# A change to a kernel

A Trainium2 kernel in Tile. Each change is traced through the code before it is run; then its result is given, and at the end why.

## The inputs

The reference program's inputs, by name, type and shape:

~~~text
x: float32 [16, 64, 256]
ctx_1024: float32 [16, 1601, 256]
L0_xattn_Wq: float32 [256, 256]
L0_xattn_bq: float32 [256]
L0_xattn_Wk: float32 [256, 256]
L0_xattn_bk: float32 [256]
L0_xattn_Wv: float32 [256, 256]
L0_xattn_bv: float32 [256]
L0_xattn_Wo: float32 [256, 256]
L0_xattn_bo: float32 [256]
L0_attn_weight_q: float32 [256, 256]
L0_attn_weight_k: float32 [256, 256]
L0_attn_weight_v: float32 [256, 256]
L0_attn_theta: float32 [256]
L0_ffn_in_proj_w: float32 [768, 256]
L0_ffn_in_proj_b: float32 [768]
L0_ffn_out_proj_w: float32 [256, 256]
L0_ffn_out_proj_b: float32 [256]
L0_ffn_ln1_g: float32 [256]
L0_ffn_ln1_b: float32 [256]
L0_ffn_ln2_g: float32 [256]
L0_ffn_ln2_b: float32 [256]
L0_ffn_wg: float32 [256, 8]
L0_ffn_w1: float32 [8, 256, 1024]
L0_ffn_b1: float32 [8, 1024]
L0_ffn_w2: float32 [8, 1024, 256]
L0_ffn_b2: float32 [8, 256]
L1_xattn_norm_w: float32 [256]
L1_xattn_norm_b: float32 [256]
L1_xattn_norm1_w: float32 [256]
L1_xattn_norm1_b: float32 [256]
L1_xattn_Wq: float32 [256, 256]
L1_xattn_bq: float32 [256]
L1_xattn_Wk: float32 [256, 256]
L1_xattn_bk: float32 [256]
L1_xattn_Wv: float32 [256, 256]
L1_xattn_bv: float32 [256]
L1_xattn_Wo: float32 [256, 256]
L1_xattn_bo: float32 [256]
L1_attn_input_weights: float32 [256, 256]
L1_attn_xis: float32 [256]
L1_attn_proj_matrix: float32 [256, 256]
L1_ffn_q_node_w: float32 [15, 256]
L1_ffn_q_node_b: float32 [15]
L1_ffn_q_w1: float32 [16, 256, 64]
L1_ffn_q_b1: float32 [16, 64]
L1_ffn_q_w2: float32 [16, 64, 256]
L1_ffn_q_b2: float32 [16, 256]
L1_ffn_k_node_w: float32 [15, 256]
L1_ffn_k_node_b: float32 [15]
L1_ffn_k_w1: float32 [16, 256, 64]
L1_ffn_k_b1: float32 [16, 64]
L1_ffn_k_w2: float32 [16, 64, 256]
L1_ffn_k_b2: float32 [16, 256]
L1_ffn_v_node_w: float32 [15, 256]
L1_ffn_v_node_b: float32 [15]
L1_ffn_v_w1: float32 [16, 256, 64]
L1_ffn_v_b1: float32 [16, 64]
L1_ffn_v_w2: float32 [16, 64, 256]
L1_ffn_v_b2: float32 [16, 256]
~~~

## The kernel

This version passes the check below. Parts that the changes do not touch are left out, as marked.

~~~python
import math
from contextlib import ExitStack
import concourse.bass as bass
import concourse.tile as tile
from concourse import mybir
from concourse._compat import with_exitstack
from concourse.masks import make_identity
F32 = mybir.dt.float32
I32 = mybir.dt.int32
AF = mybir.ActivationFunctionType
ALU = mybir.AluOpType
AX = mybir.AxisListType
PSUM = bass.MemoryType.PSUM
P = 128
D = 256
B = 16
NQ = 64
NT = B * NQ
NB = NT // P
S = 1601
NC = 13
TAIL = S - 12 * P
SCH = [(0, 512), (512, 512), (1024, 512), (1536, S - 1536)]
PARTS = [(0, 4, 4 * P), (4, 3, 3 * P), (7, 3, 3 * P), (10, 3, S - 10 * P)]
# ... lines 25 to 31 stand in the diff
VALUE_STEPS = (2, 1, 1, 2, 2, 2, 2, 1)
NEG = -3.0e38
MASKED = -1.0e30
EPS = 1e-5
GAMMA = 0.96875
TOP_K = 32
# ... lines 38 to 43 stand in the diff
COLS = {}
_at = 0
for _name, _n in (
    ("L0_xattn_bq", 2), ("L0_xattn_bk", 2), ("L0_xattn_bv", 2),
# ... lines 48 to 55 left out
ROWS = ("L0_xattn_bo", "mha_bv", "mha_bo", "ln1_g", "ln1_b", "ln2_g", "ln2_b",
        "L1_bq", "L1_bv", "L1_bo", "xis")
NODES = 15
NROWS = len(ROWS) * D + 3 * NODES
@with_exitstack
def perceiver_kernel(
    ctx: ExitStack,
    tc: tile.TileContext,
    x_in: bass.AP,
    mem: bass.AP,
    cols_in: bass.AP,
    rows_in: bass.AP,
    w_x0: bass.AP,
    w_ret: bass.AP,
    w_mha: bass.AP,
    w_gate: bass.AP,
    moe_w1: bass.AP,
    moe_w2: bass.AP,
    moe_b2: bass.AP,
    w_x1: bass.AP,
    w_rf: bass.AP,
    node_wT: bass.AP,
    fff_w1: bass.AP,
    fff_w2: bass.AP,
    fff_b2: bass.AP,
    out: bass.AP,
):
    nc = tc.nc
    const = ctx.enter_context(tc.tile_pool(name="const", bufs=1))
    small = ctx.enter_context(tc.tile_pool(name="small", bufs=3))
    def load_square(pool, src, n, name):
        t = pool.tile([P, n, 2, D], F32, name=name, tag=name)
        nc.gpsimd.dma_start(
            out=t.rearrange("p n c o -> p (n c) o"),
            in_=src.rearrange("(m p) o -> p m o", p=P),
        )
        return t
    X = const.tile([P, NB, D], F32, name="X")
# ... lines 94 to 99 left out
    rows = const.tile([P, NROWS], F32, name="rows")
    def col(name, i):
        at, n = COLS[name]
        assert i < n
        return cols[:, at + i : at + i + 1]
    def row(name):
        at = ROWS.index(name) * D
        return rows[:, at : at + D]
# ... lines 108 to 115 left out
    nc.scalar.activation(small.tile([P, 1], F32, name="root"), eps, AF.Sqrt)
# ... lines 117 to 123 left out
    def moments(src, k0, n, scale=1.0, bias=eps):
        st = small.tile([P, NB, 6], F32, name="ln_st", tag="ln_st")
        mv = small.tile([P, NB, 2], F32, name="ln_mv", tag="ln_mv")
# ... lines 127 to 129 left out
        rstd = small.tile([P, NB], F32, name="ln_rstd", tag="ln_rstd")
# ... lines 131 to 134 left out
    def layernorm(dst, src, scale=1.0, bias=eps, halves=HALVES, shared=False):
        for k0, n in halves:
            mv, rstd = moments(src, k0, n, scale, bias)
            if shared:
                off = small.tile([P, NB], F32, name="ln_off", tag="ln_off")
# ... lines 140 to 142 left out
            for k in range(n):
                if shared and k % 2:
                    nc.scalar.activation(
                        dst[:, k0 + k, :], src[:, k0 + k, :], AF.Identity,
                        bias=off[:, k : k + 1], scale=rstd[:, k : k + 1],
# ... lines 148 to 153 left out
    def transposed(src, pool, write, halves=(0, 1)):
# ... lines 155 to 168 left out
    def project_T(pool, w, src, write, halves=(0, 1)):
# ... lines 170 to 208 left out
    order = {mybir.EngineType.PE, mybir.EngineType.DVE, mybir.EngineType.Activation}
    with ExitStack() as ph:
# ... lines 211 to 213 left out
        work = ph.enter_context(tc.tile_pool(name="x0_work", bufs=2))
# ... lines 215 to 220 left out
        xnT = act.tile([P, 2, NT], F32, name="xnT", tag="b")
# ... lines 222 to 224 left out
        def normed_half(half):
            xn = act.tile([P, NB // 2, D], F32, name="xn", tag=f"a{half}")
            k0, n = HALVES[half]
            mv, rstd = moments(X, k0, n)
# ... lines 229 to 266 left out
                    pt = ps_m.tile([P, 512], F32, name="pt", tag="mm")
# ... lines 268 to 275 left out
        def scored_part(k, memTs, sco, c):
# ... lines 277 to 289 left out
            nc.scalar.activation(
                sco[:, n0 : n0 + n], sc[:, 0:n], AF.Identity, bias=qbk[:, k : k + 1],
                scale=1.0 / 16.0,
# ... lines 293 to 328 left out
                pt = ps_m.tile([P, 512], F32, name="pt", tag="mm")
# ... lines 330 to 392 left out
        with tc.manual_schedule(engines=order):
            xn = normed_half(0)
            turned_half(0, xn, (nc.scalar.copy, nc.vector.tensor_copy))
            xn = normed_half(1)
            nc.scalar.activation(small.tile([P, 1], F32, name="power"), eps, AF.Exp)
            queries(0)
            turned_half(1, xn, (nc.vector.tensor_copy, nc.vector.tensor_copy))
# ... lines 400 to 402 left out
            nc.sync.dma_start(out=rows, in_=rows_in.partition_broadcast(P))
            mems[1] = pair(1)
            last = iter(())
            nc.gpsimd.tensor_tensor(
                X, X, row("L0_xattn_bo").unsqueeze(1).to_broadcast([P, NB, D]), ALU.add
            )
            for k in range(NB):
                chosen = []
                choice = choose(sco, chosen)
                next(last, None)
                next(choice)
# ... lines 414 to 416 left out
                next(choice)
                next(last, None)
                next(choice)
                def between():
                    next(last, None)
                def behind():
                    next(choice, None)
# ... lines 424 to 427 left out
                else:
# ... lines 429 to 432 left out
                    outputs(0, lambda k, ps: nc.scalar.copy(taken[:, k : k + 2, :], ps))
                    nc.gpsimd.tensor_tensor(X[:, 0:4, :], X[:, 0:4, :], taken, ALU.add)
                last = gather(k, mems.pop(k), *chosen)
            for _ in last:
# ... lines 437 to 444 left out
    early = ExitStack()
    ps_early = early.enter_context(
        tc.tile_pool(name="x1_ps_e", bufs=2, space=PSUM, reuse_waits="tile")
# ... lines 448 to 468 stand in the diff
        mv = small.tile([P, NC, 2], F32, name="m_mv", tag="m_mv")
        nc.gpsimd.memset(mv[:, 12, :], 1.0)
        for c in range(NC):
            m = chunk(c)
            nc.vector.bn_stats(out=st[0:m, c, :], in_=mt[0:m, c, :])
            nc.vector.bn_aggr(out=mv[0:m, c, :], in_=st[0:m, c, :])
            yield
        rstd, nmean = inverse_root(mv[:, :, 1], mv[:, :, 0], NC, "m")
        for c in range(NC):
            m = chunk(c)
            nc.gpsimd.tensor_scalar(
                mt[0:m, c, :], mt[0:m, c, :], nmean[0:m, c : c + 1], rstd[0:m, c : c + 1],
# ... lines 481 to 483 left out
    def turned_mem(mt, mT, pool):
        for part, dc in TURN_STEPS:
            c0, nch, n = PARTS[part]
            pt = pool.tile([P, 512], F32, name="pt", tag="mm")
# ... lines 488 to 494 left out
            nc.scalar.activation(
                mT[:, dc, c0 * P : c0 * P + n], pt[:, 0:n], AF.Identity,
                bias=col("L1_norm_b", dc), scale=col("L1_norm_w", dc),
# ... lines 498 to 501 left out
    def keys(mT, kT, pool):
        for part, oc in KEY_STEPS:
            c0, _, n = PARTS[part]
# ... lines 505 to 515 left out
            nc.scalar.activation(
                kT[:, oc, n0 : n0 + n], ps[:, 0:n], AF.Identity, bias=col("L1_bk", oc)
            )
            yield
    def values(mT, v, pool, copy):
        c0 = 0
        for n in VALUE_STEPS:
# ... lines 523 to 535 left out
            copy(v[0:m, c0 : c0 + n, :], ps[0:m, 0:n, :])
# ... lines 537 to 545 left out
    def fetch(b):
        mems[b] = load_mem(memp, b)
        return normalise(mems[b])
    def run(steps):
        for _ in steps:
            pass
    for i in range(2):
        kvs_of[i] = x1.enter_context(tc.tile_pool(name=f"x1_kv{i}", bufs=1, reuse_waits="tile"))
    with ExitStack() as ph:
# ... lines 555 to 564 left out
        nc.scalar.activation(decay, diff, AF.Exp, scale=math.log(GAMMA))
# ... lines 566 to 593 left out
        xn = act.tile([P, NB, D], F32, name="xn")
        xnT = act.tile([P, 2, NT], F32, name="xnT")
# ... lines 596 to 640 left out
    with ExitStack() as ph:
        wp = ph.enter_context(tc.tile_pool(name="ff_w", bufs=1, reuse_waits="tile"))
        keep = ph.enter_context(tc.tile_pool(name="ff_keep", bufs=1, reuse_waits="tile"))
        dram = ph.enter_context(
            tc.tile_pool(name="ff_dram", bufs=1, space=bass.MemoryType.DRAM)
# ... lines 646 to 661 left out
        with ExitStack() as sub:
            act = sub.enter_context(tc.tile_pool(name="mha_act", bufs=1, reuse_waits="tile"))
            work = sub.enter_context(tc.tile_pool(name="mha_work", bufs=2, reuse_waits="tile"))
            wp = sub.enter_context(
                tc.tile_pool(name="mha_w", bufs=1, side="right", reuse_waits="tile")
            )
            w = load_square(wp, w_mha, 4, "w_mha")
            ps_e, ps_o = (
                sub.enter_context(
                    tc.tile_pool(name=name, bufs=2, space=PSUM, reuse_waits="tile")
# ... lines 672 to 674 left out
            same = act.tile([P, 8, 16], F32, name="same")
# ... lines 676 to 702 left out
            for gg in range(NB // 2):
                aTs = []
                for par, pool in ((0, ps_e), (1, ps_o)):
# ... lines 706 to 726 left out
                    rs = small.tile([P, 4], F32, name="rs", tag="rs")
# ... lines 728 to 731 left out
                    pt = ps_m.tile([P, 4, P], F32, name="pt", tag="mm")
# ... lines 733 to 758 left out
        def scaled(dst, src, g, then, halves=HALVES):
            for k0, n in halves:
                mv, rstd = moments(src, k0, n)
# ... lines 762 to 777 left out
        with ExitStack() as sub:
            act = sub.enter_context(tc.tile_pool(name="moe_act", bufs=1, reuse_waits="tile"))
            work = sub.enter_context(tc.tile_pool(name="moe_work", bufs=2, reuse_waits="tile"))
            ew = sub.enter_context(tc.tile_pool(name="moe_ew", bufs=2, reuse_waits="tile"))
            ps_x = sub.enter_context(
                tc.tile_pool(name="moe_ps", bufs=4, space=PSUM, reuse_waits="tile")
            )
            def load_expert(e):
# ... lines 786 to 789 left out
                b2 = ew.tile([1, D], F32, name="b2", tag="b2")
# ... lines 791 to 803 left out
            before = act.tile([P, P], F32, name="before")
# ... lines 805 to 812 left out
            mx, first, loc, slot, fits, base = (
# ... lines 814 to 818 left out
            sent = []
            for h in range(2):
# ... lines 821 to 875 left out
                for k in range(k0, k0 + n):
                    sent.append(nc.gpsimd.indirect_dma_start(
                        out=disp,
                        out_offset=bass.IndirectOffsetOnAxis(ap=to_row[:, k : k + 1], axis=0),
# ... lines 880 to 883 left out
                if h == 0:
                    nc.vector.reduce_sum(
                        out=carry[:, 0, :], in_=mask[:, ks, :].rearrange("p k e -> p e k"),
                        axis=AX.X,
# ... lines 888 to 894 left out
            for queue, (e0, n) in zip((nc.sync, nc.sync), HALVES):
# ... lines 896 to 899 left out
                for one in sent:
                    tc.add_manual_dep(
# ... lines 902 to 905 left out
                        reason="rows of disp",
# ... lines 907 to 910 left out
            for e in range(NE):
                w1, w2, b2 = experts.pop(e) if e in experts else load_expert(e)
# ... lines 913 to 940 left out
        ps_m = x1.enter_context(
            tc.tile_pool(
                name="x1_ps_m", bufs=4, space=PSUM, side="right", reuse_waits="tile"
            )
        )
        act = x1.enter_context(
            tc.tile_pool(name="x1_act", bufs=1, side="right", reuse_waits="tile")
# ... lines 948 to 966 left out
        def turned_queries(half):
            def write(c, half, ps):
                nc.scalar.activation(
                    qnT[:, c, half * 512 : (half + 1) * 512], ps, AF.Identity,
                    bias=col("L1_norm_b", c), scale=col("L1_norm_w", c),
# ... lines 972 to 989 left out
        def returned(k, mv, dst):
            back = qn[:, k, :]
            nc.gpsimd.indirect_dma_start(
                out=back, out_offset=None, in_=done,
                in_offset=bass.IndirectOffsetOnAxis(ap=from_row[:, k : k + 1], axis=0),
# ... lines 995 to 1011 left out
        def root(mv, scale, bias):
            rstd = small.tile([P, 4], F32, name="b_rstd", tag="b_rstd", bufs=2)
# ... lines 1014 to 1017 left out
        with tc.manual_schedule(engines=order):
            for k in range(4):
                returned(k, mvs[0][:, k, :], xa[:, k, :])
            rstd = root(mvs[0], 1.0, eps)
            for k in range(4):
                summed(k, xa[:, k, :], rstd[:, k : k + 1], mvs[1][:, k, :])
            rstd = root(mvs[1], 1.0 + EPS, eps2)
            off = small.tile([P, 4], F32, name="b_off", tag="b_off", bufs=1)
# ... lines 1026 to 1028 left out
            for k in range(4):
                if k % 2:
                    nc.scalar.activation(
                        qn[:, k, :], X[:, k, :], AF.Identity,
                        bias=off[:, k : k + 1], scale=rstd[:, k : k + 1],
# ... lines 1034 to 1047 left out
        ps = ps_m.tile([P, 2, D], F32, name="ps_n", tag="mm")
# ... lines 1049 to 1060 left out
    def second_half():
        rs, _ = inverse_root(mvs[2][:, :, 1], mvs[2][:, :, 0], 4, "c")
        mv = mvs[0]
# ... lines 1064 to 1068 left out
        rs, off = inverse_root(mv[:, :, 1], mv[:, :, 0], 4, "c", 1.0 + EPS, EPS * EPS)
# ... lines 1070 to 1085 left out
    slots_in, slots_out = (
# ... lines 1087 to 1095 left out
    home = {}
# ... lines 1097 to 1114 left out
    def first_homes():
        for name in "AC":
            t = memp.tile([P, NC, D], F32, name="memt", tag="memt")
            home[name] = t.rearrange("p c d -> p (c d)")
        home["M"] = new_mT().rearrange("p c s -> p (c s)")
        nc.sync.dma_start(
            out=home["A"][:, 2048:3072].rearrange("p (m o) -> p m o", o=D),
            in_=w_rf.rearrange("(m p) o -> p m o", p=P),
        )
        misc = home["C"][:, 3072:3328]
# ... lines 1125 to 1128 left out
        load_fff(0, home["A"], home["M"])
# ... lines 1130 to 1137 left out
        before = misc[:, 122:250]
# ... lines 1139 to 1143 left out
        for at, base in ((896, 0), (944, -1)):
# ... lines 1145 to 1172 left out
        for f in range(3):
            at = COLS["qkv"[f] + "_b1"][0]
            for s in range(2):
                nc.sync.dma_start(
                    out=home["M"][16 * f + s : 16 * (f + 1) : 2, 3072:3136],
                    in_=cols_in[s * 64 : (s + 1) * 64, at : at + 8].rearrange("h m -> m h"),
                )
    def misc_of(name):
        misc = home["C"][:, 3072:3328]
        if name == "nodes":
            return misc[:, 0:90].rearrange("p (c n) -> p c n", c=2)
# ... lines 1184 to 1192 stand in the diff
        return home["M"][:, 2048:3072] if i == 3 else home["V1"][:, 0:1024]
    def by_tokens(place):
# ... lines 1195 to 1201 stand in the diff
            nc.vector.bn_stats(out=st[:, k, :], in_=src[:, k, :])
# ... lines 1203 to 1214 stand in the diff
            pt = ps_m.tile([P, 512], F32, name="pt4", tag="mm")
            for j in range(4):
                nc.tensor.transpose(
                    pt[:, j * P : (j + 1) * P], src[:, j, c * P : (c + 1) * P], ident
# ... lines 1219 to 1229 left out
                        start=(dc == 0),
                        stop=(dc == 1),
                    )
            write(k, ps)
    def after_attention(h):
        k0 = h * 4
        Xh = X[:, k0 : k0 + 4, :]
        b0, b1, b2, b3 = (block_of(i) for i in ((0, 1, 2, 3) if h == 0 else (1, 2, 3, 4)))
        wrf = home["A"][:, 2048:3072].rearrange("p (n c o) -> p n c o", n=2, c=2)
        iwT, gT = wrf[:, 0, :, :], wrf[:, 1, :, :]
        nab = home["A"][:, 3072:3328]
        wfT = spare_rows[:, 0:512].rearrange("p (c o) -> p c o", c=2)
        oh, on, onT = by_tokens(b0), by_tokens(b1), by_features(b2)
        nc.sync.dma_start(
            out=oh,
# ... lines 1245 to 1248 left out
        def rates(dst, src, sq, n):
            for rc in range(2):
                rcs = slice(rc * P, (rc + 1) * P)
                pf = ps_m.tile([P, 512], F32, name="pf", tag="mm")
                for dc in range(2):
                    nc.tensor.matmul(
                        pf[:, 0:n], lhsT=gT[:, dc, rcs], rhs=src[:, dc, :],
                        start=(dc == 0), stop=False,
                    )
                for dc in range(2):
                    nc.tensor.matmul(
                        pf[:, 0:n], lhsT=nab[:, rcs], rhs=sq[:, dc, :],
                        start=False, stop=(dc == 1),
                    )
                nc.scalar.activation(dst[:, rc, :], pf[:, 0:n], AF.Exp, bias=col("xis", rc))
                yield
        if h == 0:
            nc.gpsimd.tensor_tensor(
                gT, gT, row("xis").unsqueeze(1).to_broadcast([P, 2, D]), ALU.mult
            )
            nc.gpsimd.tensor_tensor(nab, row("xis"), row("xis"), ALU.mult)
            nc.gpsimd.tensor_scalar(nab, nab, -0.5, None, ALU.mult)
# ... lines 1271 to 1317 stand in the diff
            for dc in range(2):
                nc.tensor.matmul(
                    ps[:, k, :],
                    lhsT=xnT[:, dc, k * P : (k + 1) * P],
# ... lines 1322 to 1328 left out
        at = spare_rows[:, at0 + 180 : at0 + 360].rearrange("p (k n) -> p k n", n=NODES)
        cur = spare_rows[:, at0 + 360 : at0 + 372]
        bit = spare_rows[:, at0 + 372 : at0 + 384]
        nc.vector.tensor_tensor(
            way.rearrange("p (k f) n -> p k (f n)", f=3), ps,
            rows[:, len(ROWS) * D :].unsqueeze(1).to_broadcast([P, 4, n3]), ALU.add,
# ... lines 1335 to 1339 left out
        for _ in range(3):
            nc.vector.tensor_tensor(
                at, misc_of("node").unsqueeze(1).to_broadcast(wide),
                cur.unsqueeze(2).to_broadcast(wide), ALU.is_equal,
            )
            nc.vector.tensor_tensor(at, at, way, ALU.mult)
            nc.vector.reduce_sum(out=bit, in_=at, axis=AX.X)
            nc.vector.tensor_scalar(cur, cur, 2.0, 1.0, ALU.mult, ALU.add)
            nc.vector.tensor_tensor(cur, cur, bit, ALU.add)
# ... lines 1349 to 1355 stand in the diff
        parts = part.rearrange("p (i l) -> p i l", l=LEAVES)
        by_block = [P, 4, 48]
        upto, under, of_net, nos, steps = (
            spare_rows[0:48, a:b]
            for a, b in ((896, 944), (944, 992), (992, 995), (995, 1003), (1003, 1010))
        )
        free = spare_rows[:, 1024 + h * 384 + 180 : 1024 + h * 384 + 360]
        rank, slot, far = (free[:, a : a + 12] for a in (0, 12, 24))
        nc.vector.tensor_tensor(
            oh, misc_of("leaf").unsqueeze(1).to_broadcast([P, 12, LEAVES]),
            leaf.unsqueeze(2).to_broadcast([P, 12, LEAVES]), ALU.is_equal,
# ... lines 1367 to 1374 left out
        nc.tensor.matmul(pr, lhsT=misc_of("before"), rhs=oh4, start=True, stop=False)
        for k in range(1, 4):
            nc.tensor.matmul(
                pr[:, k:4, :], lhsT=ones,
                rhs=oh4[:, k - 1 : k, :].to_broadcast([P, 4 - k, 48]),
# ... lines 1380 to 1382 left out
        n7, over = free[0:48, 36:43], free[0:48, 43:44]
        nc.vector.tensor_tensor(n7, steps, pn[0:48, 0:1].to_broadcast([48, 7]), ALU.is_lt)
        nc.vector.reduce_sum(out=over, in_=n7, axis=AX.X)
# ... lines 1386 to 1388 left out
        nc.tensor.matmul(
            pf, lhsT=over.to_broadcast([48, P]), rhs=under, start=True, stop=True
        )
        nc.vector.tensor_tensor(part.rearrange("p (k n) -> p k n", k=4), oh4, pr, ALU.mult)
        nc.vector.reduce_sum(out=rank, in_=parts, axis=AX.X)
        yield
        ends = free[0:48, 44:52]
        nc.vector.tensor_tensor(ends, nos, pe[0:48, 0:1].to_broadcast([48, 8]), ALU.is_ge)
        first = free[0:48, 148:149]
        nc.vector.tensor_tensor(first, pe[0:48, 0:1], over, ALU.subtract)
        has = free[0:48, 149:157]
        nc.vector.tensor_tensor(has, nos, first.to_broadcast([48, 8]), ALU.is_ge)
        nc.vector.tensor_tensor(has, has, ends, ALU.subtract)
        ends3 = part[0:48, 0:24].rearrange("p (f n) -> p f n", f=3)
        nc.vector.tensor_tensor(
            ends3, ends.unsqueeze(1).to_broadcast([48, 3, 8]),
            of_net.unsqueeze(2).to_broadcast([48, 3, 8]), ALU.mult,
        )
        has3 = free[0:48, 52:76].rearrange("p (f n) -> p f n", f=3)
        nc.vector.tensor_tensor(
            has3, has.unsqueeze(1).to_broadcast([48, 3, 8]),
            of_net.unsqueeze(2).to_broadcast([48, 3, 8]), ALU.mult,
        )
        pl = ps_m.tile([P, 24], F32, name="ps_c5", tag="mm")
        nc.tensor.matmul(
            pl[0:1, :], lhsT=ones[0:48, 0:1], rhs=ends3, start=True, stop=True
        )
        nc.vector.tensor_tensor(
            part.rearrange("p (k n) -> p k n", k=4), oh4,
            pf.unsqueeze(1).to_broadcast(by_block), ALU.mult,
        )
        nc.vector.reduce_sum(out=far, in_=parts, axis=AX.X)
        nc.vector.tensor_tensor(far, far, leaf, ALU.subtract)
        nc.vector.tensor_scalar(far, far, 15.0, 64.0, ALU.add, ALU.mult)
        nc.vector.scalar_tensor_tensor(far, rank, 64.0, far, ALU.is_ge, ALU.mult)
        nc.vector.scalar_tensor_tensor(slot, leaf, 64.0, rank, ALU.mult, ALU.add)
# ... lines 1425 to 1442 stand in the diff
        nc.vector.tensor_copy(over_leaf[h], ends24)
        pb = ps_m.tile([P, 24], F32, name="ps_c6", tag="mm")
        for side in range(2):
            nc.tensor.matmul(
# ... lines 1447 to 1452 stand in the diff
    with ExitStack() as ph:
        work = ph.enter_context(tc.tile_pool(name="x1_work", bufs=2, reuse_waits="tile"))
        ps_s = ph.enter_context(
            tc.tile_pool(name="x1_ps_s", bufs=1, space=PSUM, reuse_waits="tile")
        )
        def score(b, oc, part, kT):
            c0, nch, n = PARTS[part]
            scs = [ps_s.tile([P, 512], F32, name=f"sc{j}", tag=f"sc{j}") for j in range(4)]
            for j in range(4):
                rs = slice(32 * j, 32 * j + 32)
                nc.tensor.matmul(
                    scs[j][:, 0:n],
                    lhsT=qh[rs, oc, b, :, :],
                    rhs=kT[rs, oc, c0 * P : c0 * P + n],
# ... lines 1467 to 1470 left out
        def negmax(j, oc, part, sc, nmax):
            n = PARTS[part][2]
            nm = nmax[:, oc * 4 + j, part : part + 1]
            nc.vector.reduce_max(out=nm, in_=sc[:, 0:n], axis=AX.X, negate=True)
            return nm
        def exponent(j, oc, part, sc, nm, tot):
            n = PARTS[part][2]
            blk = oc * 4 + j
            aj = work.tile([P, 512], F32, name="a", tag=f"a{j}", bufs=2)
            nc.scalar.activation(
                aj[:, 0:n], sc[:, 0:n], AF.Exp, bias=nm, accum_out=tot[:, blk, part : part + 1]
            )
            return aj
        def turn_over(part, a, then):
            c0, nch, n = PARTS[part]
            aTs = []
            for c in range(nch):
                m = chunk(c0 + c)
                pt = ps_m.tile([P, 512], F32, name="pt", tag="mm")
# ... lines 1490 to 1494 left out
                if c == 1:
                    nc.scalar.copy(aT[0:m, :], pt[0:m, :])
# ... lines 1497 to 1499 left out
                aTs.append(aT)
            return aTs
        def weigh(oc, part, aTs, v, pos):
            c0, nch, n = PARTS[part]
# ... lines 1504 to 1515 left out
            nc.scalar.copy(pos[:, part, oc, :], po)
        def collect(b, pos, nmax, tot, places):
# ... lines 1518 to 1527 left out
                both = work.tile([P, 2, 8, 16], F32, name="both", tag="both", bufs=1)
# ... lines 1529 to 1536 left out
            for a0 in range(0, NPART, 2):
# ... lines 1538 to 1543 left out
                for h in range(2):
                    sl = slice(h * NQ, (h + 1) * NQ)
# ... lines 1546 to 1554 left out
            for h in range(2):
                sl = slice(h * NQ, (h + 1) * NQ)
# ... lines 1557 to 1571 left out
        with tc.manual_schedule(engines=order):
            for u in range(len(units) + 1):
# ... lines 1574 to 1577 left out
                if now is not None and now[1:] == (0, 0):
# ... lines 1579 to 1595 left out
                    if b == B - 2:
                        first_homes()
                        late = after_attention(0)
# ... lines 1599 to 1601 left out
                if now == (B - 1, 0, 1):
                    kT0, v0 = new_kv(0)
                    home["K0"] = kT0.rearrange("p c s -> p (c s)")
                    home["V0"] = v0.rearrange("p c d -> p (c d)")
                    load_fff(1, None, home["K0"])
                    load_fff(2, home["V0"], None)
                if now is not None:
                    b, part, oc = now
                    kT, _, _, nmax, tot = state[b]
                    scs = score(b, oc, part, kT)
                next(made_k, None)
                new, nms = [], []
                if now is not None:
                    for j in range(4):
                        nms.append(negmax(j, oc, part, scs[j], nmax))
                def weights(j):
                    if now is not None:
                        new.append(exponent(j, oc, part, scs[j], nms[j], tot))
                weights(0)
                next(made_k, None)
# ... lines 1622 to 1627 left out
                next(made_v, None)
                if u % 8 in (1, 2, 3):
                    next(joining, None)
                for _ in range(NORM_STEPS[u % 8]):
                    next(norms, None)
                if u % 8 == 7:
                    run(norms)
                next(turns, None)
                if u < 8:
                    for _ in range(FRONT_STEPS[u]):
                        next(front)
                for _ in range(LATE_STEPS.get(u - 8 * (B - 2), 0)):
                    next(late)
                if u > 0:
                    last = units[u - 1]
                    _, v, last_pos, last_nmax, last_tot = state[last[0]]
                    weigh(last[2], last[1], aTs, v, last_pos)
                next(made_v, None)
# ... lines 1646 to 1652 left out
    with ExitStack() as ph:
        work = ph.enter_context(tc.tile_pool(name="ft_work", bufs=2, reuse_waits="tile"))
        ps_f = ph.enter_context(tc.tile_pool(name="ft_ps", bufs=4, space=PSUM, reuse_waits="tile"))
        kT1, v1 = new_kv(1)
        home["K1"] = kT1.rearrange("p c s -> p (c s)")
        home["V1"] = v1.rearrange("p c d -> p (c d)")
        load_fff(2, None, home["K1"])
        places = [by_tokens(home[name][:, 2048:3072]) for name in ("M2", "K0", "V0", "K1")]
# ... lines 1661 to 1664 left out
        )
        amid = work.tile([P, 768], F32, name="amid", bufs=1)
        sm = amid[:, 0:256].rearrange("p (k t) -> p k t", t=NQ)
        aT = amid[:, 256:768].rearrange("p (k t) -> p k t", t=P)
        probs = w_x[:, 2, :, :].rearrange("p c o -> p (c o)").rearrange("p (k t) -> p k t", t=P)
        v = home["V1"][:, 1024:3072].rearrange("p (k d) -> p k d", d=D)
        back_of = (
# ... lines 1672 to 1679 stand in the diff
                in_=slots_in[h][f][c * 512 : (c + 1) * 512, :].rearrange("(m p) d -> p m d", p=P),
            ).ins
            for one in scattered[h, f]:
                tc.add_manual_dep(
                    read, one.name,
                    mybir.DependencyInfo(mybir.DependencyClass.Sync, mybir.DependencyReason.DATA),
                    reason="rows of slots_in",
                )
            y = filled[h, f, c] = places[(h + 3 * f + c) % 4]
            if c < 2:
                biases = fff_b2[f].rearrange("(m s) o -> s m o", s=2)
                for side in range(2):
                    nc.sync.dma_start(
# ... lines 1693 to 1699 stand in the diff
                skip_runtime_bounds_check_because="a count of at most 16, cut to 15",
            )
            first = fff_w1[f].rearrange("(c p) (l h) -> p c l h", p=P, h=WIDTH)
            second = fff_w2[f].rearrange("(l h) o -> l h o", h=WIDTH)
            at = (h + f) % 2
            for i in range(8):
                one = bass.ds(numbers[i], 1)
                sl = slice(i % 2 * 64, (i % 2 + 1) * 64)
                nc.sync.dma_start(
                    out=dealt1[at][:, i, :].rearrange("p (c h) -> p c h", c=2),
                    in_=first[:, :, one, :].rearrange("p c l h -> p c (l h)"),
                )
                nc.sync.dma_start(
# ... lines 1713 to 1721 stand in the diff
            xsT = work.tile([P, 2, 512], F32, name="xsT", tag="xsT")
            for dc in range(2):
                pt = ps_f.tile([P, 512], F32, name="pt4", tag="mm")
                for j in range(4):
# ... lines 1726 to 1732 stand in the diff
                for dc in range(2):
                    for side in range(2):
                        i = j * 2 + side
                        at = (c * 8 + i) * WIDTH
                        nc.tensor.matmul(
                            ps[side * 64 : (side + 1) * 64, j, :],
# ... lines 1739 to 1742 left out
                            rhs=xsT[:, dc, i * 64 : (i + 1) * 64],
# ... lines 1744 to 1746 left out
            hT = row(("L1_bq", "L1_bv")[(f + c) % 2]).rearrange("p (j t) -> p j t", j=4)
            if c < 2:
                for j in range(4):
                    nc.scalar.activation(
                        hT[:, j, :], ps[:, j, :], AF.Relu, bias=col("qkv"[f] + "_b1", c * 4 + j)
                    )
            else:
                b1 = over_b1[h][:, f * 8 : (f + 1) * 8].rearrange("p (j s) -> p j s", s=2)
                for side in range(2):
                    sl = slice(side * 64, (side + 1) * 64)
                    nc.vector.tensor_tensor(
                        hT[sl, :, :], ps[sl, :, :],
                        b1[sl, :, side : side + 1].to_broadcast([64, 4, 64]), ALU.add,
                    )
                nc.scalar.activation(hT, hT, AF.Relu)
            yield
            y = filled.pop((h, f, c))
# ... lines 1764 to 1769 stand in the diff
                            ps[sl, j - j0, :],
                            lhsT=hT[sl, j, :],
                            rhs=(
# ... lines 1773 to 1783 stand in the diff
            )
            yield
        def back(h, f):
            for k in range(4):
                nc.gpsimd.indirect_dma_start(
                    out=back_of[f][:, k, :] if f < 2 else v[:, h * 4 + k, :], out_offset=None,
                    in_=slots_out[h][f],
                    in_offset=bass.IndirectOffsetOnAxis(
                        ap=to_rows[h][:, 3 * k + f : 3 * k + f + 1], axis=0
                    ),
                )
        def turned_back(h, f):
            turned_half(back_of[f], lambda c, pt: nc.scalar.copy(
                (qT, kT)[f][:, c, h * 512 : (h + 1) * 512], pt
            ))
        def attended(h):
            k0 = h * 4
            ps = ps_f.tile([P, 4, NQ], F32, name="ps_s", tag="mm")
            for j in range(4):
                for hh in range(2):
                    t0 = (k0 + j) * P + hh * NQ
                    for oc in range(2):
                        nc.tensor.matmul(
                            ps[hh * NQ : (hh + 1) * NQ, j, :],
                            lhsT=qT[:, oc, t0 : t0 + NQ],
                            rhs=kT[:, oc, t0 : t0 + NQ],
                            start=(oc == 0),
                            stop=(oc == 1),
                        )
            mx = small.tile([P, 4], F32, name="mx4", tag="mx4")
            nc.vector.reduce_max(out=mx, in_=ps, axis=AX.X)
            nc.vector.tensor_tensor(
                sm, ps, mx.unsqueeze(2).to_broadcast([P, 4, NQ]), ALU.subtract
            )
            yield
            for hh in range(2):
                hs = slice(hh * NQ, (hh + 1) * NQ)
                nc.scalar.activation(probs[hs, :, hs], sm[hs, :, :], AF.Exp, scale=1.0 / 16.0)
            rs = small.tile([P, 4], F32, name="rs4", tag="rs4")
            nc.vector.reduce_sum(out=rs, in_=probs, axis=AX.X)
            nc.vector.reciprocal(rs, rs)
            yield
            pt = ps_f.tile([P, 4, P], F32, name="pt", tag="mm")
            for j in range(4):
                nc.tensor.transpose(pt[:, j, :], probs[:, j, :], ident)
            nc.vector.tensor_copy(aT, pt)
            yield
            y = places[h + 1]
            for j in range(4):
                k = k0 + j
                ps = ps_f.tile([P, D], F32, name="ps_f", tag="mm")
                nc.tensor.matmul(ps, lhsT=aT[:, j, :], rhs=v[:, k, :], start=True, stop=True)
                nc.vector.scalar_tensor_tensor(
                    y[:, j, :], ps, rs[:, j : j + 1], X[:, k, :], ALU.mult, ALU.add
                )
# ... lines 1839 to 1871 stand in the diff
        return np.reshape(v, (-1, P)).T
    in_b = i["L0_ffn_in_proj_b"]
    vectors = {
        "L0_xattn_bq": i["L0_xattn_bq"], "L0_xattn_bk": i["L0_xattn_bk"],
# ... lines 1876 to 1883 left out
    broadcast = {
# ... lines 1885 to 1887 left out
        "L1_bq": i["L1_xattn_bq"], "L1_bv": i["L1_xattn_bv"], "L1_bo": i["L1_xattn_bo"],
# ... lines 1889 to 1891 left out
    return {
        "x": np.reshape(i["x"], (NT, D)),
        "mem": i["ctx_1024"],
        "cols": np.concatenate([by_partition(vectors[n]) for n in COLS], axis=1),
        "rows": np.concatenate(
# ... lines 1897 to 1915 left out
        "node_wT": np.concatenate([i[f"L1_ffn_{f}_node_w"].T for f in "qkv"], axis=1),
# ... lines 1917 to 1920 left out
        "fff_b2": np.stack([i[f"L1_ffn_{f}_b2"] for f in "qkv"]),
    }
def kernel(**inputs):
    import numpy as np
    import concourse.bacc as bacc
    from concourse.bass_utils import run_bass_kernel_spmd
    nc = bacc.Bacc("TRN2", target_bir_lowering=False, num_devices=1)
    arrays, args = {}, []
    for name, a in _laid_out({k: np.asarray(v) for k, v in inputs.items()}).items():
        a = np.ascontiguousarray(a)
        arrays[f"in_{name}_dram"] = a
        args.append(
            nc.dram_tensor(
# ... lines 1934 to 1936 left out
    args.append(nc.dram_tensor("out_0_dram", (NT, D), F32, kind="ExternalOutput").ap())
# ... lines 1938 to 1941 left out
~~~

## The check

Each version is built for the chip and then run in the instruction-level simulator with its race detector on. The run must end, and the outputs must be finite and agree with the reference within bounds. A version can fail by a data race, a semaphore race, a deadlock, NaN or inf, wrong values, a read of memory that it has not written, or a refusal by the build. The simulator fills memory that was never written with NaN and refuses most reads of bytes that still belong to an earlier tile. Tile gives a tile its slot at its first write; tiles of one tag take their slots in the order in which the code first writes them, while other ready work may be reordered; a deadlock over slots is found when the kernel is built.

## Change 1, to the kernel above

~~~diff
--- before.py
+++ after.py
@@ -25,7 +25,7 @@
 NPART = len(PARTS)
 KEY_STEPS = ((1, 0), (3, 0), (3, 1), (1, 1), (2, 0), (2, 1), (0, 0), (0, 1))
 TURN_STEPS = ((1, 0), (1, 1), (3, 0), (3, 1), (2, 0), (2, 1), (0, 0), (0, 1))
-LATE_STEPS = {0: 3, 1: 2, 2: 1, 3: 3, 5: 1, 6: 2, 7: 3, 9: 1, 10: 2, 11: 3, 12: 1, 13: 2}
+LATE_STEPS = {0: 2, 1: 2, 2: 1, 3: 1, 4: 1, 5: 2, 7: 1, 8: 1, 9: 1, 10: 1, 11: 2, 13: 1, 14: 1, 15: 2}
 NORM_STEPS = (0, 2, 0, 1, 4, 4, 5, 0)
 FRONT_STEPS = (1, 1, 1, 0, 1, 2, 1, 1)
 BEHIND = 2000
@@ -38,6 +38,7 @@
 NE = 8
 CAP = NT // NE
 FF = 1024
+FILL = (0, 0, 1, 5, 0, 0, 0, 1, 1, 5, 0, 0, 1, 1, 1, 1, 1, 1)
 WIDTH = 64
 LEAVES = 16
 NSLOT = LEAVES * 64 + 8 * 64
@@ -448,21 +449,22 @@
     )
     w_x = load_square(wp, w_x1, 4, "w_x")
     wq, wk, wv, wo = (w_x[:, i, :, :] for i in range(4))
-    def inverse_root(variance, mean, n, tag, scale=1.0, bias=EPS):
+    def inverse_root(variance, mean, n, tag, scale=1.0, bias=EPS, engine=None):
+        engine = engine or nc.gpsimd
         var = small.tile([P, n], F32, name=f"{tag}_var", tag=f"{tag}_var", bufs=2)
-        nc.gpsimd.tensor_scalar(var, variance, scale, bias, ALU.mult, ALU.add)
+        engine.tensor_scalar(var, variance, scale, bias, ALU.mult, ALU.add)
         rstd = small.tile([P, n], F32, name=f"{tag}_rstd", tag=f"{tag}_rstd", bufs=2)
-        nc.gpsimd.tensor_scalar(
+        engine.tensor_scalar(
             rstd.bitcast(I32), var.bitcast(I32), -0.5, float(0x5F3759DF), ALU.mult, ALU.add
         )
         sq = small.tile([P, n], F32, name=f"{tag}_sq", tag=f"{tag}_sq", bufs=2)
         for _ in range(3):
-            nc.gpsimd.tensor_tensor(sq, rstd, rstd, ALU.mult)
-            nc.gpsimd.tensor_tensor(sq, sq, var, ALU.mult)
-            nc.gpsimd.tensor_scalar(sq, sq, -0.5, 1.5, ALU.mult, ALU.add)
-            nc.gpsimd.tensor_tensor(rstd, rstd, sq, ALU.mult)
+            engine.tensor_tensor(sq, rstd, rstd, ALU.mult)
+            engine.tensor_tensor(sq, sq, var, ALU.mult)
+            engine.tensor_scalar(sq, sq, -0.5, 1.5, ALU.mult, ALU.add)
+            engine.tensor_tensor(rstd, rstd, sq, ALU.mult)
         nmean = small.tile([P, n], F32, name=f"{tag}_nmean", tag=f"{tag}_nmean", bufs=2)
-        nc.gpsimd.tensor_scalar(nmean, mean, -1.0, None, ALU.mult)
+        engine.tensor_scalar(nmean, mean, -1.0, None, ALU.mult)
         return rstd, nmean
     def normalise(mt):
         st = small.tile([P, NC, 6], F32, name="m_st", tag="m_st")
@@ -1184,9 +1186,6 @@
         return {
             "node": misc[:, 90:105], "leaf": misc[:, 106:122], "before": misc[:, 122:250],
         }[name]
-    def pause(n):
-        for _ in range(n):
-            yield
     def block_of(i):
         if i < 3:
             return home["C"][:, i * 1024 : (i + 1) * 1024]
@@ -1195,7 +1194,7 @@
         return place.rearrange("p (k d) -> p k d", d=D)
     def by_features(place):
         return place.rearrange("p (c t) -> p c t", c=2)
-    def norm_steps(dst, src):
+    def norm_steps(dst, src, fast):
         st = small.tile([P, 4, 6], F32, name="c_st", tag="c_st", bufs=1)
         mv = small.tile([P, 4, 2], F32, name="c_mv", tag="c_mv", bufs=1)
         for k in range(4):
@@ -1203,12 +1202,22 @@
             nc.vector.bn_aggr(out=mv[:, k, :], in_=st[:, k, :])
             if k == 1:
                 yield
-        rs, off = inverse_root(mv[:, :, 1], mv[:, :, 0], 4, "c")
+        engine = nc.vector if fast else nc.gpsimd
+        rs, off = inverse_root(mv[:, :, 1], mv[:, :, 0], 4, "c", engine=engine)
+        if fast:
+            shift = small.tile([P, 4], F32, name="c_shift", tag="b_off", bufs=1)
+            nc.vector.tensor_tensor(shift, off, rs, ALU.mult)
         for k in range(4):
-            nc.gpsimd.tensor_scalar(
-                dst[:, k, :], src[:, k, :], off[:, k : k + 1], rs[:, k : k + 1],
-                ALU.add, ALU.mult,
-            )
+            if fast and k % 2:
+                nc.scalar.activation(
+                    dst[:, k, :], src[:, k, :], AF.Identity,
+                    bias=shift[:, k : k + 1], scale=rs[:, k : k + 1],
+                )
+            else:
+                engine.tensor_scalar(
+                    dst[:, k, :], src[:, k, :], off[:, k : k + 1], rs[:, k : k + 1],
+                    ALU.add, ALU.mult,
+                )
         yield
     def turned_half(src, write):
         for c in range(2):
@@ -1271,47 +1280,42 @@
             sq_w = b2[:, 0:512].rearrange("p (c o) -> p c o", c=2)
             nc.gpsimd.tensor_tensor(sq_w, iwT, iwT, ALU.mult)
             yield
-        yield from pause(3 * h)
-        yield from norm_steps(on, oh)
+        yield from norm_steps(on, oh, h)
         nc.gpsimd.tensor_tensor(
             oh, oh, row("L1_bo").unsqueeze(1).to_broadcast([P, 4, D]), ALU.add
         )
         nc.gpsimd.tensor_tensor(Xh, Xh, oh, ALU.add)
         if h == 0:
             yield from rates(wfT, iwT, sq_w, D)
-        else:
-            yield from pause(5)
         turned_half(on, lambda c, pt: nc.scalar.activation(
             onT[:, c, :], pt, AF.Identity,
             bias=col("L1_norm1_b", c), scale=col("L1_norm1_w", c),
         ))
         yield
-        yield from pause(h)
         by_pairs(wo, onT, lambda k, ps: nc.vector.tensor_tensor(
             Xh[:, k : k + 2, :], Xh[:, k : k + 2, :], ps, ALU.add
         ))
         yield
         xn, xnT, sq, fT = by_tokens(b1), by_features(b3), by_features(b0), by_features(b2)
-        yield from norm_steps(xn, Xh)
-        yield from pause(5 * h)
+        yield from norm_steps(xn, Xh, h)
         def squared(c, pt):
+            if h:
+                nc.vector.tensor_copy(xnT[:, c, :], pt)
+                nc.scalar.activation(sq[:, c, :], pt, AF.Square)
+                return
             nc.scalar.copy(xnT[:, c, :], pt)
             nc.gpsimd.tensor_tensor(sq[:, c, :], xnT[:, c, :], xnT[:, c, :], ALU.mult)
         turned_half(xn, squared)
         yield
-        yield from pause(2 * h)
         yield from rates(fT, xnT, sq, 512)
-        yield from pause(h)
         by_pairs(wfT, fT, lambda k, ps: nc.vector.scalar_tensor_tensor(
             Xh[:, k : k + 2, :], ps, 1.0 / 256.0, Xh[:, k : k + 2, :], ALU.mult, ALU.add
         ))
         yield
         xn, xnT = by_tokens(b1), by_features(b0)
-        yield from norm_steps(xn, Xh)
-        yield from pause(5 * h)
+        yield from norm_steps(xn, Xh, h)
         turned_half(xn, lambda c, pt: nc.scalar.copy(xnT[:, c, :], pt))
         yield
-        yield from pause(h)
         n3 = 3 * NODES
         ps = ps_m.tile([P, 4, n3], F32, name="ps_t2", tag="mm")
         for k in range(4):
@@ -1349,7 +1353,19 @@
             yield
         nc.vector.tensor_scalar(cur, cur, -float(NODES), None, ALU.add)
         yield from placed(h, cur, xn)
-    to_rows, over_leaf, over_b1, scattered = {}, {}, {}, {}
+    to_rows, rows_of, over_leaf, over_b1, over_has, scattered = {}, {}, {}, {}, {}, {}
+    def scatter(h, f):
+        sent = scattered[h, f] = []
+        for k in range(4):
+            sent.append(nc.gpsimd.indirect_dma_start(
+                out=slots_in[h][f],
+                out_offset=bass.IndirectOffsetOnAxis(
+                    ap=to_rows[h][:, 3 * k + f : 3 * k + f + 1], axis=0
+                ),
+                in_=rows_of[h][:, k, :], in_offset=None,
+            ).ins)
+            for other in sent[:-1]:
+                tc.declare_no_dep(sent[-1], other, reason="rows of slots_in")
     def placed(h, leaf, xn):
         oh = spare_rows[:, 512:704].rearrange("p (i l) -> p i l", l=LEAVES)
         part = spare_rows[:, 704:896]
@@ -1425,18 +1441,7 @@
         nc.vector.tensor_tensor(slot, slot, far, ALU.add)
         to_rows[h] = small.tile([P, 12], I32, name="to_row", tag=f"to_row{h}", bufs=1)
         nc.vector.tensor_copy(to_rows[h], slot)
-        for f in range(3):
-            sent = scattered[h, f] = []
-            for k in range(4):
-                sent.append(nc.gpsimd.indirect_dma_start(
-                    out=slots_in[h][f],
-                    out_offset=bass.IndirectOffsetOnAxis(
-                        ap=to_rows[h][:, 3 * k + f : 3 * k + f + 1], axis=0
-                    ),
-                    in_=xn[:, k, :], in_offset=None,
-                ).ins)
-                for other in sent[:-1]:
-                    tc.declare_no_dep(sent[-1], other, reason="rows of slots_in")
+        rows_of[h] = xn
         ends24 = free[0:1, 76:100]
         nc.vector.tensor_scalar(ends24, pl[0:1, :], float(LEAVES - 1), None, ALU.min)
         over_leaf[h] = free[0:1, 100:124].bitcast(I32)
@@ -1447,6 +1452,7 @@
                 pb[side * 64 : (side + 1) * 64, :], lhsT=home["M"][0:48, 3072:3136], rhs=has3,
                 start=True, stop=True,
             )
+        over_has[h] = has3
         over_b1[h] = free[:, 124:148]
         nc.vector.tensor_copy(over_b1[h], pb)
         yield
@@ -1672,8 +1678,9 @@
             by_tokens(home["C"][:, 0:1024]),
             by_tokens(w_x[:, 0:2, :, :].rearrange("p n c o -> p (n c o)")),
         )
+        leaf_b2 = home["V1"][0:48, 3072:3328]
         arrived, filled = {}, {}
-        def fetch_third(h, f, c):
+        def fetch(h, f, c):
             xs = arrived[h, f, c] = work.tile([P, 4, D], F32, name="xs", tag="xs", bufs=3)
             read = nc.sync.dma_start(
                 out=xs,
@@ -1693,7 +1700,7 @@
                         out=y[side * 64 : (side + 1) * 64, :, :],
                         in_=biases[side, c * 4 : (c + 1) * 4, :].partition_broadcast(64),
                     )
-                return
+        def deal(h, f):
             _, numbers = nc.values_load_multi_w_load_instructions(
                 over_leaf[h][0:1, f * 8 : (f + 1) * 8], engines=[mybir.EngineType.SP],
                 min_val=0, max_val=LEAVES - 1,
@@ -1713,9 +1720,6 @@
                     out=dealt2[at][sl, i // 2, :],
                     in_=second[one, :, :].rearrange("l h o -> (l h) o"),
                 )
-                nc.sync.dma_start(
-                    out=y[sl, i // 2, :], in_=fff_b2[f][one, :].to_broadcast([64, D])
-                )
         def third(h, f, c):
             xs = arrived.pop((h, f, c))
             at_of = (h + f) % 2
@@ -1726,7 +1730,7 @@
                     nc.tensor.transpose(
                         pt[:, j * P : (j + 1) * P], xs[:, j, dc * P : (dc + 1) * P], ident
                     )
-                (nc.vector.tensor_copy if dc else nc.scalar.copy)(xsT[:, dc, :], pt)
+                (nc.vector.tensor_copy if dc and h else nc.scalar.copy)(xsT[:, dc, :], pt)
             yield
             ps = ps_f.tile([P, 4, WIDTH], F32, name="ps_h", tag="mm")
             for j in range(4):
@@ -1764,6 +1768,15 @@
             for j0 in (0, 2):
                 ps = ps_f.tile([P, 2, D], F32, name="ps_y", tag="mm")
                 for j in (j0, j0 + 1):
+                    for side in range(2 if c == 2 else 0):
+                        nc.tensor.matmul(
+                            ps[side * 64 : (side + 1) * 64, j - j0, :],
+                            lhsT=over_has[h][:, f, j * 2 + side : j * 2 + side + 1]
+                            .to_broadcast([48, 64]),
+                            rhs=leaf_b2,
+                            start=True,
+                            stop=False,
+                        )
                     for side in range(2):
                         sl = slice(side * 64, (side + 1) * 64)
                         nc.tensor.matmul(
@@ -1773,11 +1786,14 @@
                                 fw2[f][sl, c * 4 + j, :] if c < 2
                                 else dealt2[at_of][sl, j, :]
                             ),
-                            start=True,
+                            start=(c < 2),
                             stop=True,
                         )
                 part = y[:, j0 : j0 + 2, :]
-                nc.vector.tensor_tensor(part, ps, part, ALU.add)
+                if c < 2:
+                    nc.vector.tensor_tensor(part, ps, part, ALU.add)
+                else:
+                    nc.scalar.copy(part, ps)
             nc.sync.dma_start(
                 out=slots_out[h][f][c * 512 : (c + 1) * 512, :].rearrange("(m p) d -> p m d", p=P),
                 in_=y,
@@ -1839,33 +1855,55 @@
                 nc.sync.dma_start(out=out[k * P : (k + 1) * P, :], in_=y[:, j, :])
                 if j % 2:
                     yield
+        THIRDS = [(h, f, c) for h in range(2) for f in range(3) for c in range(3)]
         def networks(h):
-            thirds = [(h, f, c) for f in range(3) for c in range(3)]
-            for i, (_, f, c) in enumerate(thirds):
-                if i + 2 < len(thirds):
-                    fetch_third(*thirds[i + 2])
+            for i in range(9 * h, 9 * (h + 1)):
+                _, f, c = THIRDS[i]
+                if i + 2 < 9 * (h + 1):
+                    fetch(*THIRDS[i + 2])
                 yield from third(h, f, c)
                 if c == 2:
                     back(h, f)
+                    if f == 0:
+                        deal(h, 2)
                 if c == 1 and f > 0:
                     turned_back(h, f - 1)
                     yield
-            yield from attended(h)
-        with tc.manual_schedule(engines=order):
-            for c in range(2):
-                fetch_third(0, 0, c)
-            work_of = networks(0)
+        everyone = order | {mybir.EngineType.SP}
+        with tc.manual_schedule(engines=everyone):
+            nc.sync.dma_start(out=leaf_b2, in_=fff_b2.rearrange("f l o -> (f l) o"))
             for _ in joining:
-                next(work_of)
+                next(late, None)
+            run(late)
             nc.gpsimd.memset(probs, 0.0)
             qT = act.tile([P, 2, NT], F32, name="qT", tag="a")
             kT = act.tile([P, 2, NT], F32, name="kT", tag="b")
-            for _ in after_attention(1):
-                next(work_of, None)
+            scatter(0, 0)
+            chain = after_attention(1)
+            next(chain)
+            next(chain)
             for c in range(2):
-                fetch_third(1, 0, c)
-            run(work_of)
+                fetch(0, 0, c)
+            for f in range(2):
+                deal(0, f)
+                scatter(0, f + 1)
+            first = networks(0)
+            for n in FILL:
+                for _ in range(n):
+                    next(first)
+                next(chain)
+            run(chain)
+            scatter(1, 0)
+            run(first)
+            for f in range(1, 3):
+                scatter(1, f)
+            for c in range(2):
+                fetch(1, 0, c)
+            for f in range(2):
+                deal(1, f)
+            run(attended(0))
             run(networks(1))
+            run(attended(1))
 def _laid_out(i):
     import numpy as np
     def by_partition(v):
~~~

### Trace

1. The hunks in order.
 - `LATE_STEPS`: a new spread of the steps of `late`, 19 in all against 24.
 - `FILL`: 18 numbers.
 - `inverse_root`: an `engine` argument, GpSimd by default.
 - `pause` is removed, with all its calls.
 - `norm_steps(dst, src, fast)`: for h = 1 the root runs on VectorE, with a new tile `c_shift` under tag `b_off`; odd k go to ScalarE.
 - `squared`: for h = 1, VectorE and ScalarE read `pt`.
 - `scatter(h, f)` and `rows_of`: the scatters leave `placed`, which now only keeps `xn`.
 - `over_has[h] = has3`.
 - `leaf_b2` = `home["V1"][0:48, 3072:3328]`.
 - `fetch_third` splits into `fetch` and `deal`; the per-leaf bias DMA goes.
 - `third`: for c = 2 a bias matmul opens each PSUM group, and ScalarE evacuates it.
 - The final driver is rewritten.

2. `LATE_STEPS`. Sum: 2+2+1+1+1+2+1+1+1+1+2+1+1+2 = 19. Is there a bare `next(late)` beyond the generator's end? The printed h = 0 yields up to the third normalisation's transposes are 1+2+2+1+1+2+1+2+1+2+1 = 16, and the tree loop with its `yield` adds 3 for `range(3)`, so at least 19 before `placed` is entered. It cannot run dry. The rest is drained by `next(late, None)` and `run(late)`.

3. `norm_steps` with `fast`. `shift` = `off * rs`, with `off` = -mean, so ScalarE's `rs*x + shift` equals `(x + off)*rs`. Shapes [P, 4] match, and all operands are in SBUF. The integer-view root estimate uses the same ALU operations with another engine. The VectorE and ScalarE reads of `pt` in `squared` fall under Tile's serialising of two engines on one PSUM bank. No fault here.

4. `over_has`: `has3` is `free[0:48, 52:76]`. Later columns in `free` are `ends24` 76:100, `over_leaf` 100:124, `over_b1` 124:148, `first` 148, `has` 149:157; none overlap 52:76. `free` starts at 1024 + h*384 + 180, so halves 0 and 1 are apart (1204:1384 and 1588:1768). The bytes survive until `third`.

5. `leaf_b2`: `fff_b2` as (f l) has 3*16 = 48 rows of 256, matching [48, 256]. `block_of(4)` is `V1[:, 0:1024]` and `v` is `V1[:, 1024:3072]`, so columns 3072:3328 are free of both. Written by the first DMA of the block, before its reads.

6. Bias matmul: for side 1, K is partitions 0:48 and the output partitions 64:128; the following matmul has K at 64:128 and the same output partitions. Can both write one bank × quadrant at once from different row tiles? The Trainium skill's PSUM page says two TensorE writes from different row tiles of one tiling mode into one bank × quadrant raise a collision, and that nothing in the ISA restricts it. Only `lhsT=hT[sl, j, :]` (64 rows) stands between, into the other quadrants. On the chip this is exposed; whether the race detector reports two writes of one engine is not shown by the code. The accumulate flags are right: `start=True` on the bias, `start=(c < 2)` = False after it, and j0's sums are complete before j0+1 clears the bits.

7. The moved scatter: who owns the bytes of `rows_of[0]` until the last scatter of half 0? In `after_attention(0)` the blocks are (0, 1, 2, 3), so `b1` = `block_of(1)` = `home["C"][:, 1024:2048]`. The last `xn, xnT = by_tokens(b1), by_features(b0)` makes `xn` that block, and `rows_of[h] = xn` keeps a view of it, not a copy.

8. `after_attention(1)` takes blocks (1, 2, 3, 4): `b0` = `block_of(1)`, the very same columns. `oh` = `by_tokens(b0)`, and the body issues `nc.sync.dma_start(out=oh, ...` ahead of its first yield; that yield is the `k == 1` one in `norm_steps`, because `if h == 0:` is skipped.

9. The driver by hand.
 - `run(late)`: block 1 holds half 0's normalised rows.
 - `scatter(0, 0)`: reads them, correct.
 - First `next(chain)`: traces the DMA that writes half 1's `oh` into block 1. Tile orders it after the reads of `scatter(0, 0)`.
 - Second `next(chain)`: finishes the first normalisation into `on` (block 2).
 - `for f in range(2): deal(0, f); scatter(0, f + 1)`: `scatter(0, 1)` and `scatter(0, 2)` trace `in_=rows_of[h][:, k, :]` after that write. Tile's dependency is read-after-write on `oh`.

 So `slots_in[0][1]` and `slots_in[0][2]` receive half 1's `oh` rows at half 0's slot numbers. Before the change all three scatters stood in `placed`, before `after_attention(1)` began. Could `home["C"]` have moved in between? No printed line rebinds it, and `back_of` still takes `home["C"][:, 0:1024]` as a separate block.

10. Effect: the networks f = 1 and f = 2 of half 0 feed `kT` and `v` in `attended(0)`. Every token of half 0 then attends over keys and values made from other tokens' attention outputs that were not normalised. The data are initialised and finite, and each access is ordered by Tile, so no race or NaN comes of it.

11. The end of the driver: `fetch(1, 0, 0)` sets `filled` to `places[(1 + 0 + 0) % 4]` = `places[1]` and loads the biases into it. Then `run(attended(0))` writes `y = places[h + 1]` = `places[1]` with `scalar_tensor_tensor`. `networks(1)` starts at i = 9 and fetches only THIRDS[11] onward, so `third(1, 0, 0)` adds its sums to an attention result in place of the biases. A second value fault, in half 1's queries.

12. For half 1's own scatters, `rows_of[1]` is `block_of(2)`, and after `run(chain)` no printed line writes those columns, so they read right.

13. Weighing. Steps 9 and 11 corrupt values on every schedule, because trace order itself puts the overwrite first; step 9 spoils all keys and values of half 0, too much for a tolerance. Step 6 is a possible PSUM collision but depends on the detector. The forecast is a run that ends with finite, wrong output.

Verdict before the run: it gives wrong values (chance of passing: 4 in 100).

### Result

The version failed with a data race.

~~~text
PsumBankConflict: PSUM bank conflict (core 0): PE WRITE(ps_y_14875) and the earlier PE WRITE(ps_y_14875) both use PSUM bank 3, partitions 64-95, and nothing orders them: the earlier instruction is PE instruction #6736 and engine PE is only synchronized with PE instructions through #6734. PSUM collision: two Tensor Engine matmuls from different row tiles (stationary operands at SBUF partitions 0 and 64, tiling mode 64x64) write the same PSUM bank quadrant (partitions 64-127 and 64-127) without ordering. The PE array runs different row tiles of one tiling mode concurrently; on trn2 this is NRT error 1004 (PSUM_COLLISION) at 4 or more fp32 columns per matmul and silently wrong sums at 1-2 columns.
Prior Instruction I-14877 :  PE Matmult out=[dt.float32@ps_y_14875_set+32768:[[512, 64], [1, 256]]] in=[dt.float32@v_14395_set+3072:[[3328, 48], [1, 256]], dt.float32@rows_65_set+1257:[[2861, 48], [0, 64]]] start_tensor_calc=True stop_tensor_calc=False tile_size=(64, 64) tile_position=(0, 64) 
Current Instruction I-14879 :  PE Matmult wait:S[DMAHW6_49]>=272 out=[dt.float32@ps_y_14875_set+32768:[[512, 64], [1, 256]]] in=[dt.float32@wide_14397_set+263168:[[4096, 64], [1, 256]], dt.float32@rows_65_set+184896:[[2861, 64], [1, 64]]] start_tensor_calc=False stop_tensor_calc=True tile_size=(64, 64) tile_position=(64, 64) 
~~~

## Trying a fix

Step 6 found the reported fault. The earlier ps_y_14875 matmul multiplies rows_65 by v_14395 at row tile 0, and the next uses rows 64 on, both into bank 3, partitions 64-127. The repair must put the side-1 bias operands at partition 64. Steps 9 and 11 also hold and need mending.

~~~diff
--- before.py
+++ after.py
@@ -1453,5 +1453,6 @@
                 start=True, stop=True,
             )
-        over_has[h] = has3
+        nc.sync.dma_start(out=free[64:112, 52:76], in_=free[0:48, 52:76])
+        over_has[h] = free[:, 52:76].rearrange("p (f n) -> p f n", f=3)
         over_b1[h] = free[:, 124:148]
         nc.vector.tensor_copy(over_b1[h], pb)
@@ -1679,5 +1680,5 @@
             by_tokens(w_x[:, 0:2, :, :].rearrange("p n c o -> p (n c o)")),
         )
-        leaf_b2 = home["V1"][0:48, 3072:3328]
+        leaf_b2 = home["V1"][:, 3072:3328]
         arrived, filled = {}, {}
         def fetch(h, f, c):
@@ -1772,7 +1773,8 @@
                         nc.tensor.matmul(
                             ps[side * 64 : (side + 1) * 64, j - j0, :],
-                            lhsT=over_has[h][:, f, j * 2 + side : j * 2 + side + 1]
-                            .to_broadcast([48, 64]),
-                            rhs=leaf_b2,
+                            lhsT=over_has[h][
+                                side * 64 : side * 64 + 48, f, j * 2 + side : j * 2 + side + 1
+                            ].to_broadcast([48, 64]),
+                            rhs=leaf_b2[side * 64 : side * 64 + 48, :],
                             start=True,
                             stop=False,
@@ -1845,5 +1847,5 @@
             nc.vector.tensor_copy(aT, pt)
             yield
-            y = places[h + 1]
+            y = places[2 * h]
             for j in range(4):
                 k = k0 + j
@@ -1872,5 +1874,9 @@
         everyone = order | {mybir.EngineType.SP}
         with tc.manual_schedule(engines=everyone):
-            nc.sync.dma_start(out=leaf_b2, in_=fff_b2.rearrange("f l o -> (f l) o"))
+            for side in range(2):
+                nc.sync.dma_start(
+                    out=leaf_b2[side * 64 : side * 64 + 48, :],
+                    in_=fff_b2.rearrange("f l o -> (f l) o"),
+                )
             for _ in joining:
                 next(late, None)
@@ -1879,5 +1885,6 @@
             qT = act.tile([P, 2, NT], F32, name="qT", tag="a")
             kT = act.tile([P, 2, NT], F32, name="kT", tag="b")
-            scatter(0, 0)
+            for f in range(3):
+                scatter(0, f)
             chain = after_attention(1)
             next(chain)
@@ -1887,5 +1894,4 @@
             for f in range(2):
                 deal(0, f)
-                scatter(0, f + 1)
             first = networks(0)
             for n in FILL:
~~~

Every side-1 matmul of a c = 2 group now has row tile 64, and every side-0 one row tile 0, so no bank quadrant sees both. Half 0 is scattered before its block is reused, and attended(0) writes places[0], which holds no pending biases. No space is added. The risks are the SBUF-to-SBUF copy waiting in SP's fixed order and a further fault that the collision hid, such as another overwritten view in a left-out line. Chance of passing: 80 in 100.

The patched version passed the check.

The run confirms that the patched version passes all of the check; it was not run on a chip. The patch cures the collision: both side-1 matmuls now share a row tile. The try says that the repair must put the side-1 bias operands at partition 64, but an order between the two writes would also meet the rule. The patch adds one DMA per half, which copies `free[0:48, 52:76]` to partitions 64 to 111, and a second load of the biases into `leaf_b2`. It gives up the interleaving of half 0's later scatters with `deal(0, f)`. No run tested the hunks for steps 9 and 11 alone, so they rest on the code.

## Why change 1 failed

The rule comes from the message, and the Trainium skill's PSUM page agrees: two TensorE writes from different row tiles of one tiling mode into one bank × quadrant collide, and software must order them. Tile adds nothing to queue order here. At 256 columns per matmul a chip would meet the error too.

Before the change one matmul with `start=True, stop=True` wrote each side, and the bias arrived by DMA and was added by VectorE.

The trace in hindsight. Step 6 found the exact pair, then set it aside: "whether the race detector reports two writes of one engine is not shown by the code". The check runs each version with a race detector and fails it for a data race, and the PSUM page covers this TensorE pair expressly. Step 6 also saw that only the side 0 product stands between, which does not order the pair. Step 13 then ranked it as merely possible, below value faults that are met only when outputs are compared; the conflict recurs at every c = 2, side 1.

Steps 9 and 11 hold on recount, though no run shows their wrong values. The patched version has neither: half 0's three scatters are traced before `after_attention(1)` starts, and `y = places[2 * h]` gives `places[0]` for `attended(0)`. The `LATE_STEPS` sums, 19 and 24, are right.

To carry over. When a matmul is added to those that write a PSUM bank and quadrant, whether or not it accumulates, compare the start partitions and row counts of the operands of every matmul that writes there; different row tiles of one tiling mode need ordering even though one engine issues them all.
